# A change to a kernel

A Trainium2 kernel in raw Bass. Each change is traced through the code before it is run; then its result is given, and at the end why.

## The inputs

The reference program's inputs, by name, type and shape:

~~~text
x: float32 [64, 64, 1024]
cond_512: float32 [64, 128]
L0_cond_weights: float32 [4, 64, 64, 3]
L0_cond_biases: float32 [4, 64]
L0_cond_mod_w: float32 [4, 64, 128]
L0_cond_mod_b: float32 [4, 64]
L1_cond_weights: float32 [4, 64, 64, 3]
L1_cond_biases: float32 [4, 64]
L1_cond_mod_w: float32 [4, 64, 128]
L1_cond_mod_b: float32 [4, 64]
L2_cond_weights: float32 [4, 64, 64, 3]
L2_cond_biases: float32 [4, 64]
L2_cond_mod_w: float32 [4, 64, 128]
L2_cond_mod_b: float32 [4, 64]
L3_cond_weights: float32 [4, 64, 64, 3]
L3_cond_biases: float32 [4, 64]
L3_cond_mod_w: float32 [4, 64, 128]
L3_cond_mod_b: float32 [4, 64]
~~~

## The kernel

This version passes the check below. Parts that the changes do not touch are left out, as marked.

~~~python
from contextlib import ExitStack
import numpy as np
import concourse.bass as bass
from concourse import mybir
F32 = mybir.dt.float32
F32R = mybir.dt.float32r
ALU = mybir.AluOpType
ACT = mybir.ActivationFunctionType
IDENT = ACT.Identity
NB, C, L, SD = 64, 64, 1024, 128
NBLK, NLAY, K = 4, 4, 3
NL = NBLK * NLAY
SCALE = 1.0 / float(np.sqrt(C * K ** 2))
EPS = 1e-8
M = L // 2
XW = M + 1
ZPAD = 2
GS = 8
NG = NB // GS
NR = 3
QS = 4
STEPS = [(2 * (p // (2 * NBLK)) + p % 2, (p // 2) % NBLK) for p in range(NG * NBLK)]
NS = len(STEPS)
NN = NS * GS
NQ = NN // QS
V_LEAD, G_LEAD = 6, 4
EDGE_SLOTS = (3, 4, 6, 7)
SETUP_SLOTS = (0, 1, 2, 5)
NJ = 7
ALLBLUR = [1, 6, 15, 20, 15, 6, 1]
ZP, OP, VG, EP = 0, 2, 4, 6
# ... lines 32 to 40 left out
def build(nc, x, style, weights, biases, mod_w, mod_b, ident_d, coef_d, out):
    ctx = ExitStack()
    with ctx:
        def sb(name, shape, dt=F32):
            return ctx.enter_context(nc.sbuf_tensor(name, shape, dt))
        def sem(name):
            return ctx.enter_context(nc.semaphore(name))
        ps = ctx.enter_context(nc.psum_tensor("ps", [128, 8, 512], F32))
        wT = sb("wT", [128, NL, K, C])
        w1nat = sb("w1nat", [C, NBLK, C * K])
        w0f = sb("w0f", [128, NBLK, 4, C])
        w3f = sb("w3f", [128, NBLK, 2, C])
        w2l = sb("w2l", [128, NBLK, 4, C])
        rh = sb("rh", [128, NBLK, NJ, C], F32R)
        rl = sb("rl", [128, NBLK, NJ, C], F32R)
# ... lines 56 to 59 left out
        X = sb("X", [128, NR * GS, XW])
        raw = [sb(f"raw{i}", [128, 2 * XW]) for i in range(2)]
        ot = [sb(f"ot{i}", [128, L]) for i in range(2)]
# ... lines 63 to 85 left out
        en = sb("en", [128, 2, GS, 2])
        def xcols(lo, n):
            return X[:, 2 * GS:3 * GS, :].rearrange("p s m -> p (s m)")[:, lo:lo + n]
        LC = NLAY * C
        wnat = xcols(0, NL * C * K)[0:C].rearrange("p (l w) -> p l w", l=NL)
        wsq = xcols(0, LC * K)[C:128].rearrange("p (l t c) -> p l t c", l=NLAY, t=K)
        wsum = wsq[:, :, 0, :]
        ssq = xcols(LC * K, LC)[C:128].rearrange("p (l b) -> p l b", l=NLAY)
        sall, dall, var, tmp = (xcols(NL * C * K + i * LC, LC).rearrange("p (l b) -> p l b", l=NLAY) for i in range(4))
        mwn = ot[0][:, :].rearrange("p (l d) -> p l d", l=NL // 2)
        mwT = ot[0][:, :].rearrange("p (l c) -> p l c", l=NL)
        rf = [ot[1][:, i * NJ * C:(i + 1) * NJ * C].rearrange("p (j c) -> p j c", j=NJ) for i in range(2)]
        ident = ot[1][:, 2 * NJ * C:2 * NJ * C + 128]
        style_n = ot[1][0:NB, 0:SD]
        vecn = ot[1][0:2 * NL, SD:SD + 128]
        misc = sb("misc", [128, 2 * NB + 2 * NL + NJ * K])
        styleT = misc[:, 0:NB]
        beta = misc[:, NB:2 * NB]
        vec = misc[:, 2 * NB:2 * NB + 2 * NL]
        coef = misc[:, 2 * NB + 2 * NL:2 * NB + 2 * NL + NJ * K]
        bv = xcols(LC * K + LC, 2 * NB)[C:128].rearrange("p (i b) -> p i b", i=2)
        s = {n: sem(f"s_{n}") for n in [
            "c_small",
            "tr0", "vec",
            "tr", "wT", "Sp", "sq", "Dp", "var", "rcp", "sqrt", "bp1", "bv1", "bv2", "bp2", "tabs",
            "rt", "wl", "dve_set", "z0",
            "xcopy", "xhi", "xlo", "conv0", "zhi", "zlo", "convg", "xnew",
            "w3q", "w0q", "w0h", "w0l", "V", "vf", "vh", "vl", "G", "gp", "gh", "gl",
# ... lines 114 to 116 left out
        s_raw = [sem(f"s_raw{i}") for i in range(2)]
        s_out = [sem(f"s_out{i}") for i in range(2)]
        def where(n):
            st, i = divmod(n, GS)
            g, k = STEPS[st]
            return st, k, g * GS + i, (g % NR) * GS + i
        def nth(b, k):
            g, i = divmod(b, GS)
            return STEPS.index((g, k)) * GS + i
        def loads_at(n):
            st, i = divmod(n, GS)
            if st + 2 < NS and STEPS[st + 2][1] == 0 and STEPS[st + 2][0] >= 2:
                return STEPS[st + 2][0] * GS + i
            return None
        def v_at(n):
            q, i = divmod(n + V_LEAD, QS)
            return q if i == 0 and 0 <= q < NQ else None
        def g_at(n):
            q, i = divmod(n + G_LEAD, QS)
            return q if i == 0 and 0 <= q < NQ else None
        def edge_at(n):
            st, i = divmod(n, GS)
            if -4 <= n < 0:
                return 0, n + 4
            return (st + 1, EDGE_SLOTS.index(i)) if n >= 0 and i in EDGE_SLOTS and st + 1 < NS else (None, None)
        def setup_at(n):
            st, i = divmod(n, GS)
            if n >= 0 and st % 2 == 0 and i in SETUP_SLOTS and st // 2 + 1 < NBLK:
                return st // 2 + 1, SETUP_SLOTS.index(i)
            if n >= 0 and st % 2 == 1 and i == 0 and st // 2 + 1 < NBLK:
                return st // 2 + 1, 4
            return None, None
        FIRST = -V_LEAD
        block = ctx.enter_context(nc.Block())
        @block.sync
        def _(sp):
            def load(b):
                r = raw[b % 2]
                if b >= 2:
                    sp.wait_ge(s["xcopy"], b - 1)
                else:
                    sp.wait_ge(s["z0"], 1)
                sp.dma_start(r[0:C, 1:L + 1], x[b]).then_inc(s_raw[b % 2], 16)
                sp.dma_start(r[C:128, 0:L], x[b]).then_inc(s_raw[b % 2], 16)
            def store(j):
                n = nth(2 * j + 1, NBLK - 1)
                sp.wait_ge(s["xnew"], n + 1)
                sp.wait_ge(s["oed"], 2 * j + 2)
                sp.dma_start(out[2 * j:2 * j + 2].rearrange("b c t -> (b c) t"), ot[j % 2][:, :]) \
                    .then_inc(s_out[j % 2], 16)
            sp.dma_start(ident, ident_d).then_inc(s["c_small"], 16)
            sp.dma_start(coef, coef_d).then_inc(s["c_small"], 16)
            sp.dma_start(style_n, style).then_inc(s["c_small"], 16)
            for k in range(NBLK):
                for h in range(2):
                    sp.dma_start(vecn[4 * k:4 * k + 4, h * C:(h + 1) * C], mod_b[k]).then_inc(s["c_small"], 16)
                    sp.dma_start(vecn[NL + 4 * k:NL + 4 * k + 4, h * C:(h + 1) * C], biases[k]).then_inc(s["c_small"], 16)
            for b in range(2 * GS):
                load(b)
            for n in range(NN + 1):
                if n < NN and loads_at(n) is not None:
                    load(loads_at(n))
                if n >= 1 and n % 2 == 0 and where(n - 1)[1] == NBLK - 1:
                    store(where(n - 1)[2] // 2)
            for i in range(2):
                sp.wait_ge(s_out[i], 16 * (NB // 4))
        @block.tensor
        def _(pe):
            fl = ps[:, EP:EP + 2, :].rearrange("p k n -> p (k n)")
            def setup(k, stage):
                if stage == 0:
                    pe.wait_ge(s_w[k], 48)
                    if k >= 1:
                        pe.wait_ge(s["ov"], 2 * k - 1)
                    for j in range(2):
                        pe.transpose(fl[:, j * 128:j * 128 + 128], mwn[:, 2 * k + j, :], ident)
                    for l in range(NLAY):
                        w = wnat[:, 4 * k + l, :].rearrange("p (i t) -> p i t", t=K)
                        for t in range(K):
                            a = 4 * C + (l * K + t) * C
                            for h in range(2):
                                m = pe.matmul(fl[h * C:(h + 1) * C, a:a + C], w[:, :, t], ident[0:C, 0:C],
                                              start=True, stop=True, skip_group_check=True)
                    m.then_inc(s["tr"], 1)
                elif stage == 1:
                    pe.wait_ge(s["wT"], k + 1)
                    for l in range(NLAY):
                        for h in range(2):
                            m = pe.matmul(fl[h * C:(h + 1) * C, l * NB:(l + 1) * NB], mwT[:, 4 * k + l, :], styleT,
                                          start=True, stop=True, skip_group_check=True)
                    m.then_inc(s["Sp"], 1)
                elif stage == 2:
                    pe.wait_ge(s["sq"], k + 1)
                    for l in range(NLAY):
                        for h in range(2):
                            m = pe.matmul(fl[h * C:(h + 1) * C, 512 + l * NB:512 + (l + 1) * NB], wsum[:, l, :], ssq[:, l, :],
                                          start=True, stop=True, skip_group_check=True)
                    m.then_inc(s["Dp"], 1)
                elif stage == 3:
                    pe.wait_ge(s["bv1"], k + 1)
                    for t in range(K):
                        m = pe.matmul(fl[C:128, 0:NB], wT[C:128, 4 * k + 2, t, :], bv[:, 0, :],
                                      start=(t == 0), stop=(t == K - 1), skip_group_check=True)
                    m.then_inc(s["bp1"], 1)
                else:
                    pe.wait_ge(s["bv2"], k + 1)
                    if k >= 1:
                        pe.wait_ge(s["ov"], 2 * k)
                    for h in range(2):
                        for t in range(K):
                            m = pe.matmul(fl[h * C:(h + 1) * C, 512:512 + NB], wT[C:128, 4 * k + 3, t, :], bv[:, 1, :],
                                          start=(t == 0), stop=(t == K - 1), skip_group_check=True)
                    m.then_inc(s["bp2"], 1)
            pe.wait_ge(s["c_small"], 19 * 16)
            pe.transpose(ps[:, 0, 0:NB], style_n, ident[0:NB, 0:NB])
            pe.transpose(ps[:, 0, 64:64 + 2 * NL], vecn, ident[0:2 * NL, 0:2 * NL]).then_inc(s["tr0"], 1)
            for stage in range(5):
                if stage == 1:
                    pe.wait_ge(s["vec"], 1)
                setup(0, stage)
            pe.wait_ge(s["z0"], 2)
            def products(out_ap, ah, al, bh, bl, first, last):
                pe.matmul(out_ap, ah, bh, start=first, stop=False, skip_group_check=True)
                pe.matmul(out_ap, ah, bl, start=False, stop=False, skip_group_check=True)
                return pe.matmul(out_ap, al, bh, start=False, stop=last, skip_group_check=True)
            def conv0(n):
                q, i, b = n // QS, n % QS, n % 2
                pe.wait_ge(s["xlo"], n + 1)
                if i == 0:
                    pe.wait_ge(s["w0l"], q + 1)
                if n >= 2:
                    pe.wait_ge(s["zlo"], n - 1)
                for d in range(2):
                    w = slice(d * 128, d * 128 + 128)
                    m = products(ps[:, ZP + b, :], w0h[q % 2][:, i, w], w0l[q % 2][:, i, w],
                                 xh[b][:, d:d + M], xl[b][:, d:d + M], d == 0, d == 1)
                m.then_inc(s["conv0"], 1)
            def convg(n):
# ... lines 255 to 258 left out
                if n >= 2:
                    pe.wait_ge(s["xnew"], n - 1)
                for j, d in enumerate((1, 0, -1, -2)):
                    c = slice(ZPAD + d, ZPAD + d + M)
# ... lines 263 to 265 left out
            def v_products(q):
                k = STEPS[q * QS // GS][1]
                pe.wait_ge(s["w3q"], q + 1)
                pe.wait_ge(s["wl"], k + 1)
                if q >= 1:
                    pe.wait_ge(s["gp"], q)
# ... lines 272 to 275 left out
                pe.matmul(ps[:, VG + 1, 0:QS * C].rearrange("p (s c) -> p s c", s=QS), l2, w3q[:, 1, :, :],
                          start=True, stop=True, skip_group_check=True).then_inc(s["V"], 1)
            def g_products(q):
                k = STEPS[q * QS // GS][1]
                pe.wait_ge(s["vl"], q + 1)
                pe.wait_ge(s["rt"], k + 1)
                seen = set()
                for jw in range(NJ - 1):
                    for sg in range(4):
                        for o in range(3):
                            if 4 * sg - 2 * o - 6 != 2 * jw - 8:
                                continue
                            sr = 3 - sg
                            bank, at = VG + sr // 2, (sr % 2) * QS * C
                            m = products(ps[:, bank, at:at + QS * C],
                                         rh[:, k, jw:jw + 2, :], rl[:, k, jw:jw + 2, :],
                                         vh[:, o, :, :], vl[:, o, :, :],
                                         bank not in seen, False)
                            seen.add(bank)
                m.then_inc(s["G"], 1)
            def edge(st, stage):
# ... lines 297 to 299 left out
                if stage < 3:
                    pe.wait_ge(s[("sq", "tabs" if st % 2 == 0 else "var", "bv2")[stage]], started)
                base = ps[0:C, bank, :]
                if stage == 0:
# ... lines 304 to 309 left out
                elif stage == 1:
# ... lines 311 to 316 left out
                    pe.matmul(odd, w1[:, :, 1], ze[:, :, :, 1:6], start=False, stop=True,
                              skip_group_check=True).then_inc(s["uE"], 1)
                elif stage == 2:
                    pe.wait_ge(s["ye"], st + 1)
# ... lines 321 to 333 left out
            for n in range(FIRST, NN):
                if 0 <= n + 1 < NN:
                    conv0(n + 1)
                k, stage = setup_at(n)
                if k is not None:
                    setup(k, stage)
                if g_at(n) is not None:
                    g_products(g_at(n))
                st, stage = edge_at(n)
# ... lines 343 to 351 left out
        def _(act):
# ... lines 353 to 356 left out
                              weights[k].rearrange("l o i t -> o l (i t)")).then_inc(s_w[k], 16)
                act.dma_start(w1nat[:, k, :], weights[k][1].rearrange("o i t -> o (i t)")).then_inc(s_w[k], 16)
            fl = ps[:, EP:EP + 2, :].rearrange("p k n -> p (k n)")
            def setup(k, stage):
                if stage == 0:
                    act.wait_ge(s["tr"], k + 1)
                    act.activation(mwT[:, 4 * k:4 * k + 4, :].rearrange("p l c -> p (l c)"), fl[:, 0:4 * C], ACT.Copy)
                    act.activation(wT[:, 4 * k:4 * k + 4, :, :].rearrange("p l t c -> p (l t c)"), fl[:, 4 * C:16 * C],
                                   ACT.Copy).then_inc(s["wT"], 1)
                elif stage == 2:
                    act.wait_ge(s["rcp"], k + 1)
                    act.activation(dall, tmp, ACT.Sqrt).then_inc(s["sqrt"], 1)
            for stage in range(5):
                setup(0, stage)
            act.wait_ge(s["tabs"], 1)
            act.wait_ge(s["wl"], 1)
            act.wait_ge(s["z0"], 2)
            def xhi(n):
                st, k, b, sl = where(n)
                if k == 0:
                    act.wait_ge(s["xcopy"], b + 1)
                else:
                    act.wait_ge(s["xnew"], n - 2 * GS + 1)
                    act.wait_ge(s["eap"], st - 1)
                if n >= 2:
                    act.wait_ge(s["conv0"], n - 1)
                act.activation(xh[n % 2][:, 0:XW], X[:, sl, :], IDENT, bias=Bk[:, k, b:b + 1]).then_inc(s["xhi"], 1)
            def zhi(n):
                st, k, b, sl = where(n)
# ... lines 386 to 390 left out
            def xb(n):
                st, k, b, sl = where(n)
                act.wait_ge(s["xlo"], n + 1)
                act.wait_ge(s["en"], st + 1)
                act.activation(X[:, sl, :], X[:, sl, :], IDENT, bias=Bk[:, NBLK, b:b + 1]).then_inc(s["xb"], 1)
            def w0hi(q):
                st, k, b, sl = where(q * QS)
                act.wait_ge(s["wl"], k + 1)
                if q >= 1:
                    act.wait_ge(s["w0l"], q)
                for i in range(QS):
                    ins = act.activation(w0q[:, i, :], w0f[:, k, :, :].rearrange("p j c -> p (j c)"), ACT.Copy,
                                         scale=tab["S0"][:, k, b + i:b + i + 1])
                ins.then_inc(s["w0q"], 1)
                act.wait_ge(s["w0q"], q + 1)
                if q >= 2:
                    act.wait_ge(s["conv0"], QS * (q - 1))
                act.activation(w0h[q % 2][:, :, :], w0q[:, :, :], ACT.Copy).then_inc(s["w0h"], 1)
            def vhi(q):
                act.wait_ge(s["vf"], q + 1)
                if q >= 1:
                    act.wait_ge(s["G"], q)
                act.activation(vh[:, :, :, :], vf[:, :, :, :], ACT.Copy).then_inc(s["vh"], 1)
            def ghi(q):
                act.wait_ge(s["gp"], q + 1)
                if q >= 2:
                    act.wait_ge(s["convg"], QS * (q - 1))
                for h in (slice(0, 2), slice(2, 4)):
                    act.activation(gh[q % 2][:, h, :, :], gp[:, h, :, :], ACT.Copy).then_inc(s["gh"], 1)
            xhi(0)
            for n in range(FIRST, NN):
# ... lines 422 to 426 left out
                    xhi(n + 2)
                if v_at(n - 1) is not None:
                    vhi(v_at(n - 1))
                k, stage = setup_at(n)
                if k is not None:
                    setup(k, stage)
                if n >= 0 and where(n)[1] == NBLK - 1:
                    xb(n)
                if g_at(n) is not None:
                    w0hi(g_at(n))
        @block.vector
        def _(dve):
            chain = [0]
            def link(ins):
                chain[0] += 1
                ins.then_inc(s["dve_set"], 1)
                dve.wait_ge(s["dve_set"], chain[0])
            def bc(a, n):
                return a.unsqueeze(2).broadcast_to([a.shape[0], a.shape[1], n])
            fl = ps[:, EP:EP + 2, :].rearrange("p k n -> p (k n)")
            def setup(k, stage):
                T = {n: t[:, k, :] for n, t in tab.items()}
                mb, bi = vec[:, 4 * k:4 * k + 4], [vec[:, NL + 4 * k + l:NL + 4 * k + l + 1] for l in range(NLAY)]
                def ch(a):
                    return a.broadcast_to([128, NB])
                if stage == 0:
                    dve.wait_ge(s["wT"], k + 1)
                    w = wT[C:128, 4 * k:4 * k + 4, :, :]
                    link(dve.tensor_tensor(wsq, w, w, ALU.mult))
                    link(dve.tensor_tensor(wsum, wsq[:, :, 0, :], wsq[:, :, 1, :], ALU.add))
                    link(dve.tensor_tensor(wsum, wsum, wsq[:, :, 2, :], ALU.add))
                elif stage == 1:
                    dve.wait_ge(s["Sp"], k + 1)
                    link(dve.tensor_tensor(sall, fl[:, 0:4 * NB].rearrange("p (l b) -> p l b", l=NLAY), bc(mb, NB), ALU.add))
                    dve.tensor_tensor(ssq, sall[C:128], sall[C:128], ALU.mult).then_inc(s["sq"], 1)
                elif stage == 2:
                    dve.wait_ge(s["Dp"], k + 1)
                    dve.tensor_scalar(var, fl[:, 512:512 + 4 * NB].rearrange("p (l b) -> p l b", l=NLAY),
                                      SCALE * SCALE, EPS, ALU.mult, ALU.add).then_inc(s["var"], 1)
                    dve.wait_ge(s["var"], k + 1)
                    dve.reciprocal(tmp, var).then_inc(s["rcp"], 1)
                    dve.wait_ge(s["sqrt"], k + 1)
                    link(dve.tensor_tensor(tmp, dall, dall, ALU.mult))
                    link(dve.tensor_tensor(tmp, tmp, var, ALU.mult))
                    link(dve.tensor_scalar(tmp, tmp, -0.5 * SCALE, 1.5 * SCALE, ALU.mult, ALU.add))
                    link(dve.tensor_tensor(dall, dall, tmp, ALU.mult))
                    dve.scalar_tensor_tensor(tmp[:, 0, :], var[:, 0, :], 1.0 / (SCALE * SCALE), dall[:, 0, :],
                                             ALU.mult, ALU.mult)
                    dve.tensor_copy(T["S0"], sall[:, 0, :])
                    dve.tensor_tensor(T["T1"], dall[:, 0, :], dall[:, 1, :], ALU.mult)
                    dve.tensor_tensor(T["E1"], sall[:, 2, :], sall[:, 1, :], ALU.mult)
                    dve.tensor_tensor(T["E2"], sall[:, 3, :], dall[:, 2, :], ALU.mult)
                    dve.tensor_copy(T["D3"], dall[:, 3, :])
                    dve.tensor_tensor(T["ub"], sall[:, 2, :], ch(bi[1]), ALU.mult)
                    link(dve.tensor_tensor(T["sbb"], sall[:, 3, :], ch(bi[2]), ALU.mult))
                    link(dve.tensor_tensor(T["bz"], tmp[:, 0, :], ch(bi[0]), ALU.mult))
                    dve.tensor_scalar(bv[:, 0, :], T["ub"][C:128], 2.0, None, ALU.mult).then_inc(s["bv1"], 1)
                elif stage == 3:
                    dve.wait_ge(s["bp1"], k + 1)
                    link(dve.tensor_tensor(bv[:, 1, :], fl[C:128, 0:NB], T["E2"][C:128], ALU.mult))
                    dve.tensor_tensor(bv[:, 1, :], bv[:, 1, :], T["sbb"][C:128], ALU.add).then_inc(s["bv2"], 1)
                else:
                    dve.wait_ge(s["bp2"], k + 1)
                    link(dve.tensor_tensor(T["c3"], fl[:, 512:512 + NB], T["D3"], ALU.mult))
                    link(dve.tensor_tensor(beta, T["c3"], ch(bi[3]), ALU.add))
                    link(dve.tensor_scalar(T["c3"], T["c3"], -1.0, None, ALU.mult))
                    link(dve.tensor_tensor(Bk[:, k + 1, :], Bk[:, k, :], beta, ALU.add))
                    dve.tensor_scalar(nBk[:, k + 1, :], Bk[:, k + 1, :], -1.0, None, ALU.mult).then_inc(s["tabs"], 1)
            def setup_r(k):
                for t in range(K):
                    cf = bc(coef.rearrange("p (j t) -> p j t", t=K)[:, :, t], C)
                    w = wT[:, 4 * k + 1, t, :].unsqueeze(1).broadcast_to([128, NJ, C])
                    link(dve.tensor_tensor(rf[min(t, 1)], w, cf, ALU.mult))
                    if t:
                        link(dve.tensor_tensor(rf[0], rf[0], rf[1], ALU.add))
                link(dve.tensor_copy(rh[:, k, :, :], rf[0]))
                ins = dve.tensor_tensor(rl[:, k, :, :], rf[0], rh[:, k, :, :].bitcast(F32), ALU.subtract)
                ins.then_inc(s["rt"], 1)
            link(dve.memset(Bk[:, 0, :], 0.0))
            dve.memset(gp[:, :, :, :], 0.0)
            dve.wait_ge(s["tr0"], 1)
            link(dve.tensor_copy(styleT, ps[:, 0, 0:NB]))
            dve.tensor_copy(vec, ps[:, 0, 64:64 + 2 * NL]).then_inc(s["vec"], 1)
            dve.wait_ge(s["vec"], 1)
            for stage in range(5):
                setup(0, stage)
            setup_r(0)
            dve.wait_ge(s["z0"], 2)
            def xlo(n):
                st, k, b, sl = where(n)
                dve.wait_ge(s["xhi"], n + 1)
                dve.scalar_tensor_tensor(xl[n % 2][:, 0:XW], X[:, sl, :], Bk[:, k, b:b + 1],
                                         xh[n % 2][:, 0:XW].bitcast(F32), ALU.add, ALU.subtract).then_inc(s["xlo"], 1)
            def zlo(n):
                st, k, b, sl = where(n)
                dve.wait_ge(s["zhi"], n + 1)
                dve.scalar_tensor_tensor(zl[n % 2][:, ZPAD:ZPAD + M], ps[:, ZP + n % 2, :], tab["bz"][:, k, b:b + 1],
                                         zh[n % 2][:, ZPAD:ZPAD + M].bitcast(F32), ALU.add, ALU.subtract) \
                    .then_inc(s["zlo"], 1)
            def xnew(n):
                st, k, b, sl = where(n)
                dve.wait_ge(s["convg"], n + 1)
                dve.wait_ge(s["en"], st + 1)
                o = ps[:, OP + n % 2, :]
                if k < NBLK - 1:
                    dve.scalar_tensor_tensor(X[:, sl, 1:M], o[:, 1:M], tab["D3"][:, k, b:b + 1], X[:, sl, 1:M],
                                             ALU.mult, ALU.add).then_inc(s["xnew"], 1)
                    return
                dve.wait_ge(s["xb"], b + 1)
# ... lines 536 to 541 left out
                dve.scalar_tensor_tensor(t[:, 2:L - 2:2], o[C:128, 1:M - 1], tab["D3"][C:128, k, b:b + 1],
                                         X[C:128, sl, 1:M - 1], ALU.mult, ALU.add).then_inc(s["xnew"], 1)
            def vfull(q):
                st, k, b, sl = where(q * QS)
# ... lines 546 to 551 left out
            def vlo(q):
                dve.wait_ge(s["vh"], q + 1)
                dve.tensor_tensor(vl[:, :, :, :], vf[:, :, :, :], vh[:, :, :, :].bitcast(F32),
                                  ALU.subtract).then_inc(s["vl"], 1)
# ... lines 556 to 573 left out
            def edge(st, stage):
                g, k = STEPS[st]
                b = g * GS
                base = ps[0:C, EP + stage % 2, :]
                def t(name, n):
                    return tab[name][0:C, k, b:b + GS].unsqueeze(2).unsqueeze(3).broadcast_to([C, GS, 2, n])
                if stage == 0:
                    dve.wait_ge(s["zE"], st + 1)
                    dve.tensor_tensor(ze[:, :, :, 1:6], base[:, 0:GS * 10].rearrange("p (s e t) -> p s e t", s=GS, e=2),
                                      t("bz", 5), ALU.add).then_inc(s["zv"], 1)
                elif stage == 1:
                    dve.wait_ge(s["uE"], st + 1)
                    dve.tensor_tensor(ue[:, :, :, 1:12:2], base[:, 0:GS * 12].rearrange("p (s e t) -> p s e t", s=GS, e=2),
                                      t("E1", 6), ALU.mult)
                    dve.tensor_tensor(ue[:, :, :, 2:12:2], base[:, GS * 12:GS * 22].rearrange("p (s e t) -> p s e t", s=GS, e=2),
                                      t("E1", 5), ALU.mult).then_inc(s["uv"], 1)
                elif stage == 2:
                    dve.wait_ge(s["sE"], st + 1)
                    sv_ = base[:, 0:GS * 12].rearrange("p (s e t) -> p s e t", s=GS, e=2)
                    for e in range(2):
                        ins = dve.scalar_tensor_tensor(se[:, :, e, 2 - 2 * e:8 - 2 * e], sv_[:, :, e, :], 0.25,
                                                       tab["E2"][0:C, k, b:b + GS].unsqueeze(2).broadcast_to([C, GS, 6]),
                                                       ALU.mult, ALU.mult)
                    ins.then_inc(s["sv"], 1)
                else:
                    dve.wait_ge(s["oE"], st + 1)
                    o = ps[:, EP + 1, 0:GS * 4].rearrange("p (s t) -> p s t", s=GS)
                    dve.scalar_tensor_tensor(oe[:, :, :, :].rearrange("p s e t -> p s (e t)"), o, 0.125,
                                             tab["D3"][:, k, b:b + GS].unsqueeze(2).broadcast_to([128, GS, 4]),
                                             ALU.mult, ALU.mult) \
                        .then_inc(s["ov"], 1)
            xlo(0)
            for n in range(FIRST, NN):
# ... lines 607 to 611 left out
                    zlo(n + 1)
                if v_at(n - 1) is not None:
                    vlo(v_at(n - 1))
                k, stage = setup_at(n)
                if k is not None:
                    setup(k, stage)
                    if stage == 3:
                        setup_r(k)
                st, stage = edge_at(n)
                if st is not None:
                    edge(st, stage)
# ... lines 623 to 629 left out
        def _(pool):
            counts, open_ = {}, {}
            def sig(ins, name="chp", by=1):
                ins.then_inc(s[name], by)
                counts[name] = open_[name] = counts.get(name, 0) + by
            def fence():
                for name, n in open_.items():
                    pool.wait_ge(s[name], n)
                open_.clear()
            def link(ins):
                sig(ins)
                fence()
# ... lines 642 to 646 left out
            for a in (xe, ze, ue, ye, se):
                link(pool.memset(a[:, :, :, :], 0.0))
            sig(pool.memset(w0f[:, :, :, :], 0.0), "z0")
            sig(pool.memset(w3f[:, :, :, :], 0.0))
            link(pool.memset(w2l[:, :, :, :], 0.0))
            for a in (zh[0], zh[1], zl[0], zl[1]):
                link(pool.memset(a[:, :].bitcast(F32), 0.0))
            sig(pool.memset(en[:, :, :, :], 0.0), "z0")
            def setup(k):
                pool.wait_ge(s["wT"], k + 1)
                fence()
                lo, hi = slice(0, C), slice(C, 128)
                w = wnat[:, 4 * k + 2, :].rearrange("p (i t) -> p t i", t=K)
                moves = [(lo, w2l[lo, k, 0], w[:, 0]), (lo, w2l[lo, k, 1], w[:, 1]), (lo, w2l[lo, k, 2], w[:, 2]),
                         (hi, w2l[hi, k, 1], w[:, 0]), (hi, w2l[hi, k, 2], w[:, 1]), (hi, w2l[hi, k, 3], w[:, 2])]
                w = {l: wT[:, 4 * k + l, :, :] for l in (0, 3)}
                moves += [(h, w0f[h, k, slot], w[0][h, t]) for h, slot, t in
                          ((lo, 0, 0), (lo, 2, 2), (lo, 3, 1), (hi, 0, 1), (hi, 1, 0), (hi, 3, 2))]
                moves += [(h, w3f[h, k, slot], w[3][h, t]) for h, slot, t in ((lo, 0, 0), (lo, 1, 2), (hi, 0, 1))]
                for half in (lo, hi):
                    for h, dst, src in moves:
                        if h == half:
                            sig(pool.tensor_copy(dst, src))
                    fence()
                sig(pool.memset(b1[:, 0, 0, 0:1], 0.0), "wl")
                fence()
            setup(0)
            pool.wait_ge(s["tabs"], 1)
            def xcopy(b):
                pool.wait_ge(s_raw[b % 2], 32 * (b // 2 + 1))
                if b >= NR * GS:
                    pool.wait_ge(s["xnew"], nth(b - NR * GS, NBLK - 1) + 1)
                sl = (b // GS % NR) * GS + b % GS
                sig(pool.tensor_copy(X[:, sl, :], raw[b % 2][:, 0:2 * XW:2]), "xcopy")
            def w3s(q):
                st, k, b, sl = where(q * QS)
                if q >= 1:
                    pool.wait_ge(s["V"], q)
                e = tab["E2"][:, k, b:b + QS].unsqueeze(1).unsqueeze(3).broadcast_to([128, 2, QS, C])
                w = w3f[:, k, :, :].unsqueeze(2).broadcast_to([128, 2, QS, C])
                sig(pool.tensor_tensor(w3q[:, :, :, :], w, e, ALU.mult), "w3q")
            def w0lo(q):
                pool.wait_ge(s["w0h"], q + 1)
                sig(pool.tensor_tensor(w0l[q % 2][:, :, :], w0q[:, :, :], w0h[q % 2][:, :, :].bitcast(F32),
                                   ALU.subtract), "w0l")
# ... lines 692 to 696 left out
            def x_ends(st):
                g, k = STEPS[st]
                return X[:, (g % NR) * GS:(g % NR + 1) * GS, :]
            def edge_x(st):
                g, k = STEPS[st]
                b = g * GS
                if k == 0:
                    pool.wait_ge(s["xcopy"], b + GS)
                else:
                    pool.wait_ge(s["xnew"], GS * (st - 1))
                    pool.wait_ge(s["eap"], st - 1)
                if st >= 1:
                    pool.wait_ge(s["zE"], st)
# ... lines 710 to 719 left out
                sig(pool.tensor_tensor(xf, xf, tab["S0"][0:C, k, b:b + GS].unsqueeze(2).broadcast_to([C, GS, 14]),
                                   ALU.mult), "xe")
            def edge_z(st):
                g, k = STEPS[st]
                b = g * GS
# ... lines 725 to 774 left out
            def edge_apply(st):
                g, k = STEPS[st]
                b = g * GS
                pool.wait_ge(s["xnew"], GS * (st + 1))
                xv, ev = x_ends(st), en[:, st % 2, :, :]
                fence()
# ... lines 781 to 784 left out
                    sig(pool.tensor_copy(xv[0:C, :, 0], nBk[0:C, k + 1, b:b + GS]), "eap")
# ... lines 786 to 788 left out
            def finish(n):
                st, k, b, sl = where(n)
                pool.wait_ge(s["en"], st + 1)
                j = b // 2
                if j >= 2:
                    pool.wait_ge(s_out[j % 2], 16 * (j // 2))
                t = ot[j % 2][(b % 2) * C:(b % 2 + 1) * C, :]
                ev = en[:, st % 2, b % GS, :]
                fence()
                link(pool.tensor_copy(t[:, 0:L - 1:L - 2], ev[C:128]))
                sig(pool.tensor_copy(t[:, 1:L:L - 2], ev[0:C]), "oed")
                fence()
            w3s(0)
            for b in range(GS):
                xcopy(b)
            for n in range(FIRST, NN):
                st, i = divmod(n, GS)
                if n >= 0:
                    if STEPS[st][1] == NBLK - 1:
                        finish(n)
                    if loads_at(n) is not None:
                        xcopy(loads_at(n))
                    if n < 2:
                        for b in range(GS + 4 * n, GS + 4 * n + 4):
                            xcopy(b)
                    if i == 1 and setup_at(n)[0] is not None:
                        setup(setup_at(n)[0])
                if n < 0:
                    for at, stage in ((-5, edge_x), (-4, edge_z), (-3, edge_u), (-2, edge_s), (-1, edge_o)):
                        if n == at:
                            stage(0)
                if n >= 1 and n % GS == 1 and st >= 1:
# ... lines 821 to 831 left out
def kernel(**inputs):
# ... lines 833 to 836 left out
    def dram(name, a):
        a = np.ascontiguousarray(a)
        arrays[name] = a
        return nc.dram_tensor(name, a.shape, mybir.dt.from_np(a.dtype), kind="ExternalInput").ap()
    x = dram("x_in", inputs["x"])
    style = dram("style_in", inputs["cond_512"])
    weights, biases, mod_w, mod_b = (
        [dram(f"{what}{k}_in", inputs[f"L{k}_cond_{what}"]) for k in range(NBLK)]
        for what in ("weights", "biases", "mod_w", "mod_b"))
    ident_d = dram("ident_in", np.eye(128, dtype=np.float32))
    coef_d = dram("coef_in", blur_table())
    out = nc.dram_tensor("out_x", (NB, C, L), F32, kind="ExternalOutput").ap()
# ... lines 849 to 852 left out
~~~

## The check

Each version is built for the chip and then run in the instruction-level simulator with its race detector on. The run must end, and the outputs must be finite and agree with the reference within bounds. A version can fail by a data race, a semaphore race, a deadlock, NaN or inf, wrong values, a read of memory that it has not written, or a refusal by the build. The simulator fills memory that was never written with NaN and refuses most reads of bytes that still belong to an earlier tile. The race detector takes semaphore waits and drains, with what follows from them, as order. Queue order serves between TensorE's matmuls and transposes, except in the row-tile case below; on another engine it does not order a compute instruction's write after an earlier compute instruction's read, whatever the distance. It also counts as data races, when nothing orders them, two engines on one PSUM bank and 32-partition quadrant, reads included; two matmuls from different row tiles of one tiling mode into one bank and quadrant; and two Pool instructions in which different Q7 cores both read or both write the same 16 partitions, the cores being counted from each operand's start partition. A wait on an engine's compute instruction covers its earlier compute instructions. Most reads of SBUF or PSUM bytes last written under another tensor's name are refused, padding included.

## Change 1, to the kernel above

~~~diff
--- before.py
+++ after.py
@@ -25,7 +25,8 @@
 NQ = NN // QS
 V_LEAD, G_LEAD = 6, 4
 EDGE_SLOTS = (3, 4, 6, 7)
-SETUP_SLOTS = (0, 1, 2, 5)
+SETUP_SLOTS = {0: (0,), 1: (1,), 2: (2,), 3: ("newton",), 4: ("tables",), 5: (3,), 6: ("R0",), 7: ("R1",), 8: (4,),
+               9: ("R2",), 10: ("R3",)}
 NJ = 7
 ALLBLUR = [1, 6, 15, 20, 15, 6, 1]
 ZP, OP, VG, EP = 0, 2, 4, 6
@@ -97,7 +98,7 @@
         rf = [ot[1][:, i * NJ * C:(i + 1) * NJ * C].rearrange("p (j c) -> p j c", j=NJ) for i in range(2)]
         ident = ot[1][:, 2 * NJ * C:2 * NJ * C + 128]
         style_n = ot[1][0:NB, 0:SD]
-        vecn = ot[1][0:2 * NL, SD:SD + 128]
+        vecn = ot[1][0:2 * NL, SD:SD + C]
         misc = sb("misc", [128, 2 * NB + 2 * NL + NJ * K])
         styleT = misc[:, 0:NB]
         beta = misc[:, NB:2 * NB]
@@ -107,7 +108,7 @@
         s = {n: sem(f"s_{n}") for n in [
             "c_small",
             "tr0", "vec",
-            "tr", "wT", "Sp", "sq", "Dp", "var", "rcp", "sqrt", "bp1", "bv1", "bv2", "bp2", "tabs",
+            "tr", "wT", "Sp", "sq", "Dp", "var", "rcp", "sqrt", "bp1", "bv1", "bv2", "bp2", "tabs", "w03",
             "rt", "wl", "dve_set", "z0",
             "xcopy", "xhi", "xlo", "conv0", "zhi", "zlo", "convg", "xnew",
             "w3q", "w0q", "w0h", "w0l", "V", "vf", "vh", "vl", "G", "gp", "gh", "gl",
@@ -140,12 +141,10 @@
                 return 0, n + 4
             return (st + 1, EDGE_SLOTS.index(i)) if n >= 0 and i in EDGE_SLOTS and st + 1 < NS else (None, None)
         def setup_at(n):
-            st, i = divmod(n, GS)
-            if n >= 0 and st % 2 == 0 and i in SETUP_SLOTS and st // 2 + 1 < NBLK:
-                return st // 2 + 1, SETUP_SLOTS.index(i)
-            if n >= 0 and st % 2 == 1 and i == 0 and st // 2 + 1 < NBLK:
-                return st // 2 + 1, 4
-            return None, None
+            if n == -5:
+                return 0, (3, 4)
+            k, i = n // (2 * GS) + 1, n % (2 * GS)
+            return (k, SETUP_SLOTS.get(i, ())) if 0 <= n and k < NBLK else (None, ())
         FIRST = -V_LEAD
         block = ctx.enter_context(nc.Block())
         @block.sync
@@ -165,12 +164,11 @@
                 sp.dma_start(out[2 * j:2 * j + 2].rearrange("b c t -> (b c) t"), ot[j % 2][:, :]) \
                     .then_inc(s_out[j % 2], 16)
             sp.dma_start(ident, ident_d).then_inc(s["c_small"], 16)
-            sp.dma_start(coef, coef_d).then_inc(s["c_small"], 16)
             sp.dma_start(style_n, style).then_inc(s["c_small"], 16)
             for k in range(NBLK):
-                for h in range(2):
-                    sp.dma_start(vecn[4 * k:4 * k + 4, h * C:(h + 1) * C], mod_b[k]).then_inc(s["c_small"], 16)
-                    sp.dma_start(vecn[NL + 4 * k:NL + 4 * k + 4, h * C:(h + 1) * C], biases[k]).then_inc(s["c_small"], 16)
+                sp.dma_start(vecn[4 * k:4 * k + 4, :], mod_b[k]).then_inc(s["c_small"], 16)
+                sp.dma_start(vecn[NL + 4 * k:NL + 4 * k + 4, :], biases[k]).then_inc(s["c_small"], 16)
+            sp.dma_start(coef, coef_d).then_inc(s["c_small"], 16)
             for b in range(2 * GS):
                 load(b)
             for n in range(NN + 1):
@@ -183,6 +181,10 @@
         @block.tensor
         def _(pe):
             fl = ps[:, EP:EP + 2, :].rearrange("p k n -> p (k n)")
+            def twice(at, n, a, b, first=True, last=True):
+                for h in range(2):
+                    m = pe.matmul(fl[h * C:(h + 1) * C, at:at + n], a, b, start=first, stop=last, skip_group_check=True)
+                return m
             def setup(k, stage):
                 if stage == 0:
                     pe.wait_ge(s_w[k], 48)
@@ -194,23 +196,17 @@
                         w = wnat[:, 4 * k + l, :].rearrange("p (i t) -> p i t", t=K)
                         for t in range(K):
                             a = 4 * C + (l * K + t) * C
-                            for h in range(2):
-                                m = pe.matmul(fl[h * C:(h + 1) * C, a:a + C], w[:, :, t], ident[0:C, 0:C],
-                                              start=True, stop=True, skip_group_check=True)
+                            m = twice(a, C, w[:, :, t], ident[0:C, 0:C])
                     m.then_inc(s["tr"], 1)
                 elif stage == 1:
                     pe.wait_ge(s["wT"], k + 1)
                     for l in range(NLAY):
-                        for h in range(2):
-                            m = pe.matmul(fl[h * C:(h + 1) * C, l * NB:(l + 1) * NB], mwT[:, 4 * k + l, :], styleT,
-                                          start=True, stop=True, skip_group_check=True)
+                        m = twice(l * NB, NB, mwT[:, 4 * k + l, :], styleT)
                     m.then_inc(s["Sp"], 1)
                 elif stage == 2:
                     pe.wait_ge(s["sq"], k + 1)
                     for l in range(NLAY):
-                        for h in range(2):
-                            m = pe.matmul(fl[h * C:(h + 1) * C, 512 + l * NB:512 + (l + 1) * NB], wsum[:, l, :], ssq[:, l, :],
-                                          start=True, stop=True, skip_group_check=True)
+                        m = twice(512 + l * NB, NB, wsum[:, l, :], ssq[:, l, :])
                     m.then_inc(s["Dp"], 1)
                 elif stage == 3:
                     pe.wait_ge(s["bv1"], k + 1)
@@ -222,15 +218,16 @@
                     pe.wait_ge(s["bv2"], k + 1)
                     if k >= 1:
                         pe.wait_ge(s["ov"], 2 * k)
-                    for h in range(2):
-                        for t in range(K):
-                            m = pe.matmul(fl[h * C:(h + 1) * C, 512:512 + NB], wT[C:128, 4 * k + 3, t, :], bv[:, 1, :],
-                                          start=(t == 0), stop=(t == K - 1), skip_group_check=True)
+                    for t in range(K):
+                        m = twice(512, NB, wT[C:128, 4 * k + 3, t, :], bv[:, 1, :], t == 0, t == K - 1)
                     m.then_inc(s["bp2"], 1)
-            pe.wait_ge(s["c_small"], 19 * 16)
+            pe.wait_ge(s["c_small"], (3 + 2 * NBLK) * 16)
             pe.transpose(ps[:, 0, 0:NB], style_n, ident[0:NB, 0:NB])
-            pe.transpose(ps[:, 0, 64:64 + 2 * NL], vecn, ident[0:2 * NL, 0:2 * NL]).then_inc(s["tr0"], 1)
-            for stage in range(5):
+            for h in range(2):
+                m = pe.matmul(ps[h * C:(h + 1) * C, 0, NB:NB + 2 * NL], vecn, ident[0:2 * NL, 0:2 * NL],
+                              start=True, stop=True, skip_group_check=True)
+            m.then_inc(s["tr0"], 1)
+            for stage in range(3):
                 if stage == 1:
                     pe.wait_ge(s["vec"], 1)
                 setup(0, stage)
@@ -334,9 +331,10 @@
             for n in range(FIRST, NN):
                 if 0 <= n + 1 < NN:
                     conv0(n + 1)
-                k, stage = setup_at(n)
-                if k is not None:
-                    setup(k, stage)
+                k, stages = setup_at(n)
+                for stage in stages:
+                    if stage in range(5):
+                        setup(k, stage)
                 if g_at(n) is not None:
                     g_products(g_at(n))
                 st, stage = edge_at(n)
@@ -357,19 +355,39 @@
                               weights[k].rearrange("l o i t -> o l (i t)")).then_inc(s_w[k], 16)
                 act.dma_start(w1nat[:, k, :], weights[k][1].rearrange("o i t -> o (i t)")).then_inc(s_w[k], 16)
             fl = ps[:, EP:EP + 2, :].rearrange("p k n -> p (k n)")
+            def xcopy(b):
+                act.wait_ge(s_raw[b % 2], 32 * (b // 2 + 1))
+                if b >= NR * GS:
+                    act.wait_ge(s["xnew"], nth(b - NR * GS, NBLK - 1) + 1)
+                    act.wait_ge(s["eap"], nth(b - NR * GS, NBLK - 1) // GS)
+                sl = (b // GS % NR) * GS + b % GS
+                act.activation(X[:, sl, :], raw[b % 2][:, 0:2 * XW:2], ACT.Copy).then_inc(s["xcopy"], 1)
             def setup(k, stage):
                 if stage == 0:
                     act.wait_ge(s["tr"], k + 1)
                     act.activation(mwT[:, 4 * k:4 * k + 4, :].rearrange("p l c -> p (l c)"), fl[:, 0:4 * C], ACT.Copy)
                     act.activation(wT[:, 4 * k:4 * k + 4, :, :].rearrange("p l t c -> p (l t c)"), fl[:, 4 * C:16 * C],
                                    ACT.Copy).then_inc(s["wT"], 1)
+                elif stage == 1:
+                    act.wait_ge(s["wT"], k + 1)
+                    if k == 0:
+                        act.wait_ge(s["z0"], 1)
+                    lo, hi = slice(0, C), slice(C, 128)
+                    for h, dst, l, t in ((lo, w0f[:, k, 0], 0, 0), (lo, w0f[:, k, 2], 0, 2), (lo, w0f[:, k, 3], 0, 1),
+                                         (hi, w0f[:, k, 0], 0, 1), (hi, w0f[:, k, 1], 0, 0), (hi, w0f[:, k, 3], 0, 2),
+                                         (lo, w3f[:, k, 0], 3, 0), (lo, w3f[:, k, 1], 3, 2), (hi, w3f[:, k, 0], 3, 1)):
+                        ins = act.activation(dst[h], wT[h, 4 * k + l, t, :], ACT.Copy)
+                    ins.then_inc(s["w03"], 1)
                 elif stage == 2:
                     act.wait_ge(s["rcp"], k + 1)
                     act.activation(dall, tmp, ACT.Sqrt).then_inc(s["sqrt"], 1)
-            for stage in range(5):
-                setup(0, stage)
-            act.wait_ge(s["tabs"], 1)
-            act.wait_ge(s["wl"], 1)
+            for b in range(4):
+                xcopy(b)
+            setup(0, 0)
+            setup(0, 1)
+            setup(0, 2)
+            for b in range(4, GS):
+                xcopy(b)
             act.wait_ge(s["z0"], 2)
             def xhi(n):
                 st, k, b, sl = where(n)
@@ -395,7 +413,8 @@
                 act.activation(X[:, sl, :], X[:, sl, :], IDENT, bias=Bk[:, NBLK, b:b + 1]).then_inc(s["xb"], 1)
             def w0hi(q):
                 st, k, b, sl = where(q * QS)
-                act.wait_ge(s["wl"], k + 1)
+                act.wait_ge(s["bv1"], k + 1)
+                act.wait_ge(s["w03"], k + 1)
                 if q >= 1:
                     act.wait_ge(s["w0l"], q)
                 for i in range(QS):
@@ -427,11 +446,18 @@
                     xhi(n + 2)
                 if v_at(n - 1) is not None:
                     vhi(v_at(n - 1))
-                k, stage = setup_at(n)
-                if k is not None:
-                    setup(k, stage)
+                k, stages = setup_at(n)
+                for stage in stages:
+                    if stage in (0, 1, 2):
+                        setup(k, stage)
                 if n >= 0 and where(n)[1] == NBLK - 1:
                     xb(n)
+                if n >= 0 and loads_at(n) is not None:
+                    xcopy(loads_at(n))
+                if n in (-5, -3, -2, -1):
+                    at = GS + 2 * (-5, -3, -2, -1).index(n)
+                    xcopy(at)
+                    xcopy(at + 1)
                 if g_at(n) is not None:
                     w0hi(g_at(n))
         @block.vector
@@ -465,11 +491,13 @@
                                       SCALE * SCALE, EPS, ALU.mult, ALU.add).then_inc(s["var"], 1)
                     dve.wait_ge(s["var"], k + 1)
                     dve.reciprocal(tmp, var).then_inc(s["rcp"], 1)
+                elif stage == "newton":
                     dve.wait_ge(s["sqrt"], k + 1)
                     link(dve.tensor_tensor(tmp, dall, dall, ALU.mult))
                     link(dve.tensor_tensor(tmp, tmp, var, ALU.mult))
                     link(dve.tensor_scalar(tmp, tmp, -0.5 * SCALE, 1.5 * SCALE, ALU.mult, ALU.add))
                     link(dve.tensor_tensor(dall, dall, tmp, ALU.mult))
+                elif stage == "tables":
                     dve.scalar_tensor_tensor(tmp[:, 0, :], var[:, 0, :], 1.0 / (SCALE * SCALE), dall[:, 0, :],
                                              ALU.mult, ALU.mult)
                     dve.tensor_copy(T["S0"], sall[:, 0, :])
@@ -481,6 +509,17 @@
                     link(dve.tensor_tensor(T["sbb"], sall[:, 3, :], ch(bi[2]), ALU.mult))
                     link(dve.tensor_tensor(T["bz"], tmp[:, 0, :], ch(bi[0]), ALU.mult))
                     dve.tensor_scalar(bv[:, 0, :], T["ub"][C:128], 2.0, None, ALU.mult).then_inc(s["bv1"], 1)
+                elif stage in ("R0", "R1", "R2"):
+                    t = int(stage[1])
+                    w = wT[:, 4 * k + 1, t, :].unsqueeze(1).broadcast_to([128, NJ, C])
+                    link(dve.tensor_tensor(rf[min(t, 1)], w, bc(coef.rearrange("p (j t) -> p j t", t=K)[:, :, t], C),
+                                           ALU.mult))
+                    if t:
+                        link(dve.tensor_tensor(rf[0], rf[0], rf[1], ALU.add))
+                elif stage == "R3":
+                    link(dve.tensor_copy(rh[:, k, :, :], rf[0]))
+                    dve.tensor_tensor(rl[:, k, :, :], rf[0], rh[:, k, :, :].bitcast(F32),
+                                      ALU.subtract).then_inc(s["rt"], 1)
                 elif stage == 3:
                     dve.wait_ge(s["bp1"], k + 1)
                     link(dve.tensor_tensor(bv[:, 1, :], fl[C:128, 0:NB], T["E2"][C:128], ALU.mult))
@@ -492,25 +531,14 @@
                     link(dve.tensor_scalar(T["c3"], T["c3"], -1.0, None, ALU.mult))
                     link(dve.tensor_tensor(Bk[:, k + 1, :], Bk[:, k, :], beta, ALU.add))
                     dve.tensor_scalar(nBk[:, k + 1, :], Bk[:, k + 1, :], -1.0, None, ALU.mult).then_inc(s["tabs"], 1)
-            def setup_r(k):
-                for t in range(K):
-                    cf = bc(coef.rearrange("p (j t) -> p j t", t=K)[:, :, t], C)
-                    w = wT[:, 4 * k + 1, t, :].unsqueeze(1).broadcast_to([128, NJ, C])
-                    link(dve.tensor_tensor(rf[min(t, 1)], w, cf, ALU.mult))
-                    if t:
-                        link(dve.tensor_tensor(rf[0], rf[0], rf[1], ALU.add))
-                link(dve.tensor_copy(rh[:, k, :, :], rf[0]))
-                ins = dve.tensor_tensor(rl[:, k, :, :], rf[0], rh[:, k, :, :].bitcast(F32), ALU.subtract)
-                ins.then_inc(s["rt"], 1)
             link(dve.memset(Bk[:, 0, :], 0.0))
             dve.memset(gp[:, :, :, :], 0.0)
             dve.wait_ge(s["tr0"], 1)
             link(dve.tensor_copy(styleT, ps[:, 0, 0:NB]))
-            dve.tensor_copy(vec, ps[:, 0, 64:64 + 2 * NL]).then_inc(s["vec"], 1)
+            dve.tensor_copy(vec, ps[:, 0, NB:NB + 2 * NL]).then_inc(s["vec"], 1)
             dve.wait_ge(s["vec"], 1)
-            for stage in range(5):
+            for stage in (0, 1, 2, "newton", "tables", "R0", "R1", "R2", "R3"):
                 setup(0, stage)
-            setup_r(0)
             dve.wait_ge(s["z0"], 2)
             def xlo(n):
                 st, k, b, sl = where(n)
@@ -612,11 +640,9 @@
                     zlo(n + 1)
                 if v_at(n - 1) is not None:
                     vlo(v_at(n - 1))
-                k, stage = setup_at(n)
-                if k is not None:
+                k, stages = setup_at(n)
+                for stage in stages:
                     setup(k, stage)
-                    if stage == 3:
-                        setup_r(k)
                 st, stage = edge_at(n)
                 if st is not None:
                     edge(st, stage)
@@ -659,10 +685,6 @@
                 w = wnat[:, 4 * k + 2, :].rearrange("p (i t) -> p t i", t=K)
                 moves = [(lo, w2l[lo, k, 0], w[:, 0]), (lo, w2l[lo, k, 1], w[:, 1]), (lo, w2l[lo, k, 2], w[:, 2]),
                          (hi, w2l[hi, k, 1], w[:, 0]), (hi, w2l[hi, k, 2], w[:, 1]), (hi, w2l[hi, k, 3], w[:, 2])]
-                w = {l: wT[:, 4 * k + l, :, :] for l in (0, 3)}
-                moves += [(h, w0f[h, k, slot], w[0][h, t]) for h, slot, t in
-                          ((lo, 0, 0), (lo, 2, 2), (lo, 3, 1), (hi, 0, 1), (hi, 1, 0), (hi, 3, 2))]
-                moves += [(h, w3f[h, k, slot], w[3][h, t]) for h, slot, t in ((lo, 0, 0), (lo, 1, 2), (hi, 0, 1))]
                 for half in (lo, hi):
                     for h, dst, src in moves:
                         if h == half:
@@ -671,15 +693,10 @@
                 sig(pool.memset(b1[:, 0, 0, 0:1], 0.0), "wl")
                 fence()
             setup(0)
-            pool.wait_ge(s["tabs"], 1)
-            def xcopy(b):
-                pool.wait_ge(s_raw[b % 2], 32 * (b // 2 + 1))
-                if b >= NR * GS:
-                    pool.wait_ge(s["xnew"], nth(b - NR * GS, NBLK - 1) + 1)
-                sl = (b // GS % NR) * GS + b % GS
-                sig(pool.tensor_copy(X[:, sl, :], raw[b % 2][:, 0:2 * XW:2]), "xcopy")
             def w3s(q):
                 st, k, b, sl = where(q * QS)
+                pool.wait_ge(s["bv1"], k + 1)
+                pool.wait_ge(s["w03"], k + 1)
                 if q >= 1:
                     pool.wait_ge(s["V"], q)
                 e = tab["E2"][:, k, b:b + QS].unsqueeze(1).unsqueeze(3).broadcast_to([128, 2, QS, C])
@@ -799,22 +816,15 @@
                 sig(pool.tensor_copy(t[:, 1:L:L - 2], ev[0:C]), "oed")
                 fence()
             w3s(0)
-            for b in range(GS):
-                xcopy(b)
             for n in range(FIRST, NN):
                 st, i = divmod(n, GS)
                 if n >= 0:
                     if STEPS[st][1] == NBLK - 1:
                         finish(n)
-                    if loads_at(n) is not None:
-                        xcopy(loads_at(n))
-                    if n < 2:
-                        for b in range(GS + 4 * n, GS + 4 * n + 4):
-                            xcopy(b)
-                    if i == 1 and setup_at(n)[0] is not None:
+                    if 1 in setup_at(n)[1]:
                         setup(setup_at(n)[0])
                 if n < 0:
-                    for at, stage in ((-5, edge_x), (-4, edge_z), (-3, edge_u), (-2, edge_s), (-1, edge_o)):
+                    for at, stage in ((-6, edge_x), (-4, edge_z), (-3, edge_u), (-2, edge_s), (-1, edge_o)):
                         if n == at:
                             stage(0)
                 if n >= 1 and n % GS == 1 and st >= 1:
~~~

### Trace

1. The diff in order.
   - `SETUP_SLOTS` becomes a dict: PE stages stay at slots 0, 1, 2, 5, 8, and DVE gains "newton", "tables" and R0 to R3.
   - `vecn` narrows to 64 columns of `ot[1]`. A semaphore `w03` is added. `setup_at` is rewritten, with block 0's stages 3 and 4 at n=-5.
   - SP: `vecn` is loaded once and `coef` last.
   - PE: a `twice` helper, a `c_small` target of (3+2*NBLK)*16, and two matmuls for `vec` into bank 0.
   - ACT: takes over `xcopy` (X, raw, `eap`), and the w0f/w3f fills as stage 1 with `w03`. `w0hi` waits on bv1 and w03.
   - DVE: stage 2 is split and `setup_r` becomes R0 to R3.
   - Pool: loses its w0f/w3f moves, its tabs wait and `xcopy`. `w3s` gains two waits, and `edge_x(0)` moves to n=-6.

2. Small loads. `ident`, `style_n`, 4*2 vector pieces and `coef` make 11 DMAs, 176 in all. The PE target is (3+8)*16 = 176. Waiting for the full total covers every piece, and DVE's read of `coef` in R0 follows `tr0`. This agrees.

3. The `vec` matmuls. lhsT is `vecn` [32, 64] and rhs is ident [32, 32], so each output is [64, 32] at columns 64:96 of bank 0, on partitions 0:64 and 64:128. `start=True` clears written-bits but not data, as the Trainium skill's PSUM page states, so the style transpose in columns 0:64 stays readable. Both operands start at partition 0, so no second row tile appears. DVE reads after `tr0`, which sits on the last matmul. `vecn` occupies columns 128:192 of `ot[1]` and ident 896:1024, with no overlap. Closed.

4. `setup_at`.
   - At n=-5 it gives (0, (3, 4)).
   - n=0, 1, 2 give k=1 stages 0, 1, 2; n=5 gives 3; n=8 gives 4.
   - n=32 to 42 serve k=3. At n=48, k would be 4, so it returns nothing.
   - PE and DVE filter the same numbered stages in the same order. At n=-5 PE stage 3 waits bv1 (given before DVE's loop), and stage 4 waits bv2, which DVE's stage 3 gives. No cycle.
   - Do banks 6 and 7 stay guarded? PE stage 4 waits bv2 before `edge(0,0)` at n=-4. For bank 7, DVE's stage 4 read precedes its own edge stages. The `started` lines are left out, but the order of PE stages around the edge slots is unchanged for k>=1.

5. ACT's `xcopy` at the start. `load(0)` and `load(1)` wait `z0>=1`, and `load(2)` waits `xcopy>=1`, which ACT's `xcopy(0)` gives. ACT copies 0 to 3, runs setup 0, 1, 2, then copies 4 to 7. At n=-5, -3, -2, -1 it copies pairs 8-9, 10-11, 12-13, 14-15. SP finishes `load(15)` once xcopy is 14. Pool's `edge_x(0)` needs xcopy>=8, which is given before ACT's loop. There is no deadlock.

6. ACT's later `xcopy`. b=16 at n=48 writes slot 16, which held the setup scratch. Could Pool still be reading `wnat` for k=3? Pool's `setup(3)` raises wl to 4. PE's `v_products(12)` at n=42 waits it, and ACT reaches that through V, `vfull` and `vf` in `vhi(12)` at n=43 (`vfull`'s body is partly unseen). For b=24 at n=56 the waits are xnew>=49 and eap>=6. The step's `xnew` waits `en` and, through `xb`, ACT's own earlier read. An ordering was supplied here.

7. Tables. Pool's lost tabs wait is replaced by bv1 in `w3s(0)`. The instructions writing S0, E2 and bz all precede the bv1 increment on DVE, so it covers them. `nBk` is first used in `edge_apply(0)`, after xnew>=8. `xhi(0)` reads `Bk[:, 0]`, whose memset precedes rcp>=1, already waited. The printed reads close.

8. ACT stage 1, block 0. It waits `s["wT"]` and then `act.wait_ge(s["z0"], 1)`. It writes `w0f[:, 0]` slots and then `w3f[lo, 0, 0]`, `w3f[lo, 0, 1]`, `w3f[hi, 0, 0]`. Both tensors are also zeroed by Pool:
   `sig(pool.memset(w0f[:, :, :, :], 0.0), "z0")`
   `sig(pool.memset(w3f[:, :, :, :], 0.0))`
   `link(pool.memset(w2l...))`, later `sig(pool.memset(en...), "z0")`.
   The first z0 increment belongs to the w0f memset. A wait on it covers that memset and earlier ones. The w3f memset is the next instruction and signals `chp`. Only z0=2, at `en`, comes after it, behind the fence of the w2l link.

9. Does another wait on ACT cover the w3f memset before stage 1?
   - `xcopy(0..3)` waits `s_raw`. SP issued those loads after z0>=1 and xcopy counts only.
   - `setup(0,0)` waits tr>=1. PE got there through c_small and s_w. PE's own `z0>=2` comes after its stages 0 to 2.
   - `wT` is ACT's own semaphore.
   - `act.wait_ge(s["z0"], 2)` stands after `setup(0,2)` and `xcopy(7)`, hence after the writes.
   - In the other direction, Pool waits on ACT's `wT` only in `setup(0)`, after its memsets were issued. Nothing holds the memset back until ACT has written, or holds ACT back until the memset is done.
   The left-out ACT lines lie inside the initial weight-load loop; no printed line shows an order there. Formerly both accesses were Pool's: `fence()` in `setup` came between the memset and the copies.

10. Consequence of step 8. Pool's memset covers all partitions and all four k of `w3f`, and ACT writes 64 columns of slots 0 and 1 for k=0. These bytes overlap, both accesses are writes, and the engines differ. In time the memset may well finish before the weights arrive and are transposed, so values may come out right. Between instructions of two engines, the race detector takes only waits and drains, with what follows from them, as order. For k>=1, ACT has already passed z0>=2. The w0f half is sound, since z0=1 covers it.

11. Remaining places. `w3s` waits w03, so Pool's read of `w3f` follows ACT's writes. `w0hi` waits bv1 and w03. R0 to R3 link each dependent pair, and `rt` is raised at n=42, ahead of `g_products(12)` at n=44. Nothing here fails earlier.

12. Weighing. Counts, stage placement and the moved `xcopy` close on the printed lines. The unclosed pair is Pool's `memset(w3f)` against ACT's block-0 fills of `w3f`, where `z0>=1` is one increment too early. No printed path orders it on any schedule, and it arises during setup. The forecast is a data race.

Verdict before the run: it fails with a data race (chance of passing: 7 in 100).

### Result

The version failed with a data race.

~~~text
RaceCondition: Single-core race (core 0)
WRITE(w3f) without proper synchronization with prior op WRITE(w3f) which is Pool instruction #17, but this WRITE is only synchronized with Pool instructions through #16.
Prior Instruction I-15924 :  PL Memset out=[dt.float32@w3f_set:[[512, 128], [1, 512]]] mode=Const constant=0  update:S[s_chp]++1
Current Instruction I-9387 : ACT Activation out=[dt.float32@w3f_set:[[512, 64], [1, 64]]] in=[dt.float32@wT_set+576:[[3072, 64], [1, 64]], 0, 1, 0] func=ActivationFunctionType.Copy 
~~~

## Trying a fix

Steps 8 to 10 found this fault. Pool instruction #17 is the `w3f` memset, signalling `s_chp`; `z0>=1` reaches only #16, the `w0f` memset. ACT I-9387 is the first `w3f` fill. Zeroing `w3f` before the instruction that raises `z0` makes the existing wait cover both.

~~~diff
--- before.py
+++ after.py
@@ -673,6 +673,6 @@
             for a in (xe, ze, ue, ye, se):
                 link(pool.memset(a[:, :, :, :], 0.0))
+            sig(pool.memset(w3f[:, :, :, :], 0.0))
             sig(pool.memset(w0f[:, :, :, :], 0.0), "z0")
-            sig(pool.memset(w3f[:, :, :, :], 0.0))
             link(pool.memset(w2l[:, :, :, :], 0.0))
             for a in (zh[0], zh[1], zl[0], zl[1]):
~~~

With the memsets swapped, the first `z0` increment follows both, so ACT's `z0>=1` covers the `w3f` zeroing as an earlier Pool instruction. Counts stay the same: `z0` still reaches 2 at `en`, and the `w2l` link still fences both signals. No wait is added and no instruction moves across one, so there is no new cycle. The remaining risk is a second fault around the moved `xcopy` or the split setup, where some `eap` and `edge_apply` lines are left out; a pass is likely. Chance of passing: 82 in 100.

The patched version passed the check.

The run confirms that with the `w3f` memset ahead of the signalling one, the order that ACT lacked is there. The patched version was not run on a chip. The patch cures the fault and keeps the counts and the whole change. It adds one order that the fault does not need: SP's `load(0)` and `load(1)`, which wait `z0` at 1, now also follow the `w3f` memset. The pass shows that the check raised nothing in the left-out lines either, but not why they hold.

## Why change 1 failed

The rule, from the message and the check, is that a wait on an engine's compute instruction covers that one and its earlier compute instructions, none after it. Before the change, Pool's `link` of the `w2l` memset fenced the open `chp` signal before Pool's own copies; moving the copies to ACT left that fence behind. The Trainium skill's architecture overview calls unsynchronised access by independent engines a real hazard, so a chip lacks this order too. A late memset would erase weights; that it happens is not run.

The trace in hindsight. The forecast before the run was right. Step 8 decided it, by assigning the first `z0` increment to the `w0f` memset and `chp` to the `w3f` one; step 9 ruled out the other printed waits. Recounted: 11 DMAs make 176; `load(15)` waits `xcopy` at 14; `nth(0, 3)` + 1 is 49 with `eap` at 6; `v_at(42)` and `g_at(44)` are both 12. Step 6 leans on the partly left-out `vfull`, step 4 on the left-out `started`, and step 9 on ACT lines left out in the weight-load loop. The result settles the last of these doubts. The patched version leaves the lines of steps 4 and 6 as they were and passed, so the simulator raised nothing there.

To carry over. When writes move from the engine that zeroed a buffer to another engine, find for each buffer which instruction raises the semaphore now waited on, and check that it is that buffer's memset, a later compute instruction on the same engine, or one that waits or drains order after it. Where it is not, moving the memset ahead of the signalling instruction, if that is a compute instruction on the same engine, supplies the order and leaves the semaphore's counts alone.
